# A change to a kernel

A Trainium2 kernel in raw Bass. Each change is traced through the code before it is run; then its result is given, and at the end why.

## The inputs

The reference program's inputs, by name, type and shape:

~~~text
x: float32 [8, 64, 512]
ctx_1024: float32 [8, 1601, 512]
mask_SxS2_ik0: int32 [64, 1601]
L0_xattn_Wq: float32 [512, 512]
L0_xattn_Wk: float32 [512, 512]
L0_xattn_Wv: float32 [512, 512]
L0_xattn_gru_wih: float32 [1536, 512]
L0_xattn_gru_whh: float32 [1536, 512]
L0_xattn_gru_bih: float32 [1536]
L0_xattn_gru_bhh: float32 [1536]
L0_xattn_slot_norm_w: float32 [512]
L0_xattn_input_norm_w: float32 [512]
L0_attn_ln_w: float32 [512]
L0_attn_ln_b: float32 [512]
L0_attn_A_log: float32 [512, 16]
L0_attn_B_mat: float32 [512, 16]
L0_attn_C_mat: float32 [512, 16]
L0_attn_D_vec: float32 [512]
L0_attn_out_w: float32 [512, 512]
L0_attn_out_b: float32 [512]
L0_attn_ln2_w: float32 [512]
L0_attn_ln2_b: float32 [512]
L0_attn_ffn1_w: float32 [2048, 512]
L0_attn_ffn1_b: float32 [2048]
L0_attn_ffn2_w: float32 [512, 2048]
L0_attn_ffn2_b: float32 [512]
L0_ffn_conv_w: float32 [512, 512, 3]
L0_ffn_conv_b: float32 [512]
L0_ffn_wqkv: float32 [1536, 512]
L0_ffn_bqkv: float32 [1536]
L0_ffn_wo: float32 [512, 512]
L0_ffn_bo: float32 [512]
L0_ffn_ln1_g: float32 [512]
L0_ffn_ln1_b: float32 [512]
L0_ffn_gate_w: float32 [512, 8]
L0_ffn_gate_b: float32 [8]
L0_ffn_w1: float32 [8, 512, 2048]
L0_ffn_b1: float32 [8, 2048]
L0_ffn_w2: float32 [8, 2048, 512]
L0_ffn_b2: float32 [8, 512]
L0_ffn_ln2_g: float32 [512]
L0_ffn_ln2_b: float32 [512]
L1_xattn_Wq: float32 [512, 512]
L1_xattn_bq: float32 [512]
L1_xattn_Wk: float32 [512, 512]
L1_xattn_bk: float32 [512]
L1_xattn_Wv: float32 [512, 512]
L1_xattn_bv: float32 [512]
L1_xattn_Wo: float32 [512, 512]
L1_xattn_bo: float32 [512]
L1_attn_Wq: float32 [512, 512]
L1_attn_bq: float32 [512]
L1_attn_Wk: float32 [512, 512]
L1_attn_bk: float32 [512]
L1_attn_Wv: float32 [512, 512]
L1_attn_bv: float32 [512]
L1_attn_Wo: float32 [512, 512]
L1_attn_bo: float32 [512]
L1_ffn_router_w: float32 [512, 8]
L1_ffn_w1: float32 [8, 512, 2048]
L1_ffn_w2: float32 [8, 2048, 512]
~~~

## The kernel

This version passes the check below. Parts that the changes do not touch are left out, as marked.

~~~python
import numpy as np
import concourse.bass as bass
from concourse import mybir
from contextlib import ExitStack, contextmanager
FP32, BF16, I32 = mybir.dt.float32, mybir.dt.bfloat16, mybir.dt.int32
FP32R = mybir.dt.float32r
ALU, ACT, AX = mybir.AluOpType, mybir.ActivationFunctionType, mybir.AxisListType
B, S, D = 8, 64, 512
T = B * S
P = 128
KC = D // P
M = 1601
# ... lines 13 to 16 left out
H, HD = 16, 32
# ... lines 18 to 47 left out
SQ = ["ident", "ones_d", "ones", "causal0", "causal1", "earlier", "rot"]
class Marks:
    def __init__(self):
        self.at, self.per = {}, {}
# ... lines 52 to 63 left out
        self.new.at[name] = self.new.at[other] if other else (self.own_key, self.count[self.own_key], self.inside)
    def done(self, name, back=0):
        key, n, loop = self.marks.at.get(name, (self.own_key, 1, None))
        per, reps = self.marks.per.get((loop, key), (0, 1))
        if loop is None:
            return self.sems[key], n
        if loop == self.inside:
            assert n - per * back >= 0, (name, n, per)
            return self.sems[key], n - per * back + self.i * per
        return self.sems[key], n + per * (reps - 1)
# ... lines 74 to 81 left out
        self.new.at[name] = (key, self.count[key], loop)
# ... lines 83 to 89 left out
        before = dict(self.count)
# ... lines 91 to 104 left out
def build(nc, marks, new, t, stages=(1, 2, 3, 4, 5, 6)):
    ctx = ExitStack()
    with ctx:
# ... lines 108 to 111 left out
        def part(name, of, k=0, n=D):
            return nc.alloc_sbuf_tensor_at(name, [P, KC, n], FP32R, offset=address[of] + round(4 * k * KC * D))
        X = sb("X", [P, KC, T])
        TS = [sb(f"T{k}", [P, KC, T]) for k in range(6)]
# ... lines 116 to 127 left out
        C = {n: sq[:, k, :] for k, n in enumerate(SQ)}
        vec = sb("vec", [P, NVEC])
        rows = sb("rows", [P, NROW])
        gw = sb("gw", [P, 2 * KC * E_ + HD - E_])
# ... lines 132 to 161 left out
        PS = ctx.enter_context(nc.psum_tensor("PS", [P, 8, 512], FP32))
        def v(name, c=0):
            k = VAT[name] + c
            return vec[:, k:k + 1]
# ... lines 166 to 173 left out
        if 1 in stages:
# ... lines 175 to 181 left out
        if 2 in stages:
            order += [(n, AT[n]) for n in ["s2.out"] + [f"s2.ffn{1 if x[0] == 'a' else 2}_{x[1]}" for x in EXPERT]]
        if 3 in stages:
            order += [(n, AT[n]) for n in SMALL if n.startswith("s3.")] + [("s3.moe", None)]
        for st in (4, 5):
            if st in stages:
                order += [(n, AT[n]) for n in SMALL if n.startswith(f"s{st}.")]
        if 6 in stages:
            order += [("s6.moe", None)]
        slot, before, place = {}, {}, 0
        last = [None] * RING
        for name, tile in order:
# ... lines 194 to 200 left out
            else:
                slot[name] = OWN_SLOT.get(name, place % RING)
# ... lines 203 to 205 left out
        before_wk_high = before.get("s4.wo")
        if 4 in stages:
            before["s4.wo"] = "s4.wk"
            if 5 in stages:
                before["s5.wq"] = "s4.wv"
# ... lines 211 to 215 left out
        if 6 in stages and 5 in stages:
            home6 = [(x, f"spare_loaded{k}", "s4.v3.3") for k, x in enumerate([RA4[1], RA4[2], RB4[2], probs6, SQ1[:, :, :]])]
            home6 += [(ring[slot[f"s5.{w}"]][:, :, :], f"weights_loaded{slot[f's5.{w}']}", f"s5.{w}.used") for w in ("wq", "wk", "wv")]
            home6 += [(RA4[0], "spare_loaded5", "s5.at.T3.3"), (ring[slot["s5.wo"]][:, :, :], f"weights_loaded{slot['s5.wo']}", "s5.wo.used")]
# ... lines 220 to 230 left out
        bank_reader = {}
        def linear_pe(pe, at, tag, terms, banks, outs, after=(), chunks=None):
            for due in at.last(*after):
                pe.wait_ge(*due)
            for n, oc in enumerate(outs):
                k = banks[n % len(banks)]
                if bank_reader.get(k):
# ... lines 238 to 254 left out
        def chunk_steps(name, suffix=""):
            return [f"{name}{c}{suffix}" for c in range(KC)]
        NTG = T // P
        MEAN, RSTD, RSTD2 = (rstd[:, k * P:(k + 1) * P] for k in range(3))
        def norm_var(pe, at, tag, squared):
            if bank_reader.get(6):
                pe.wait_ge(*at.done(bank_reader[6]))
            for c in range(KC):
                pe.wait_ge(*at.done(f"{tag}.square.{c}"))
                mm = pe.matmul(bank(6), C["ones_d"], squared[:, c, :], start=(c == 0), stop=(c == KC - 1))
            mm.then_inc(*at.step(f"{tag}.var"))
            bank_reader[6] = f"{tag}.root"
        def token_sums(pe, at, done, x, ready, cols):
            for c in range(KC):
                if c < len(ready):
                    pe.wait_ge(*at.done(ready[c]))
                for u in range(NTG):
                    mm = pe.matmul(PS[u * HD:(u + 1) * HD, 6, cols], C["ones_d"][:, 0:HD], x[:, c, u * P:(u + 1) * P],
                                   start=(c == 0), stop=(c == KC - 1))
            mm.then_inc(*at.step(done))
        def spread(k0):
            return PS[:, k0:k0 + NTG, 3 * P:4 * P]
        def by_group(a):
            return a.rearrange("p (u t) -> p u t", u=NTG)
        def spread_pe(pe, at, done, ready, x, k0):
            pe.wait_ge(*at.done(ready))
            for u in range(NTG):
                r = slice(u * HD, (u + 1) * HD)
                mm = pe.matmul(PS[:, k0 + u, 3 * P:4 * P], C["ident"][r, u * HD:u * HD + 1].broadcast_to([HD, P]), x[r, :], start=True, stop=True)
            mm.then_inc(*at.step(done))
        def norm_mean(pe, at, tag, x, after, k0=0):
            if bank_reader.get(6):
                pe.wait_ge(*at.done(bank_reader[6]))
            token_sums(pe, at, f"{tag}.mean", x, after, slice(0, P))
            for k in range(k0, k0 + NTG):
                if k != 6 and bank_reader.get(k):
                    pe.wait_ge(*at.done(bank_reader[k]))
            spread_pe(pe, at, f"{tag}.mean.all", f"{tag}.mean.out", MEAN, k0)
        def norm_squares(pe, at, tag, squared):
            token_sums(pe, at, f"{tag}.var", squared, [f"{tag}.square.{c}" for c in range(KC)], slice(P, 2 * P))
            bank_reader[6] = f"{tag}.root"
        def norm_scale(pe, at, tag, k0=0):
            spread_pe(pe, at, f"{tag}.scale", f"{tag}.inverse", RSTD2 if tag == "s2.ln1" else RSTD, k0)
            bank_reader.update({k0 + u: f"{tag}.done" for u in range(NTG)})
        constants = sq[:, :, :].rearrange("p a k -> p (a k)").bitcast(BF16)[:, 0:512]
        def turn_over(pe, at, n, k=7):
            pe.wait_ge(*at.done("idb"))
            if bank_reader.get(k):
# ... lines 303 to 314 stand in the diff
            act.activation(RSTD, PS[:, 6, P:2 * P], ACT.Sqrt, bias=v(eps)).then_inc(*at.step(f"{tag}.root"))
        def norm_act(act, at, tag, eps, xc):
            act.activation(unread[:, :], C["ident"][:, 0:1], ACT.Sqrt).then_inc(*at.step())
            for c in range(KC):
                act.wait_ge(*at.done(f"{tag}.centred.{c}"))
                act.activation(TS[5][:, c, :], xc[:, c, :], ACT.Square).then_inc(*at.step(f"{tag}.square.{c}"))
            norm_root(act, at, tag, eps)
        def norm_centre(dve, at, tag, x, xc, k0=0):
            dve.wait_ge(*at.done(f"{tag}.mean"))
            dve.tensor_copy(MEAN, PS[:, 6, 0:P]).then_inc(*at.step(f"{tag}.mean.out"))
            dve.wait_ge(*at.done(f"{tag}.mean.all"))
            for c in range(KC):
                dve.tensor_tensor(by_group(xc[:, c, :]), by_group(x[:, c, :]), spread(k0), ALU.subtract).then_inc(*at.step(f"{tag}.centred.{c}"))
        def norm_inverse(dve, at, tag):
            dve.wait_ge(*at.done(f"{tag}.root"))
            dve.reciprocal(RSTD, RSTD).then_inc(*at.step(f"{tag}.inverse"))
        def norm_apply(dve, at, tag, xc, y, w=None, b=None, k0=0, cs=range(KC)):
            dve.wait_ge(*at.done(f"{tag}.scale"))
            for c in cs:
                if w:
                    op = dve.scalar_tensor_tensor(out=by_group(y[:, c, :]), in0=by_group(xc[:, c, :]), scalar=v(w, c), in1=spread(k0),
                                                    op0=ALU.mult, op1=ALU.mult)
                else:
                    op = dve.tensor_tensor(by_group(y[:, c, :]), by_group(xc[:, c, :]), spread(k0), ALU.mult)
                op.then_inc(*at.step(f"{tag}.done.{c}"))
                if b:
                    dve.wait_ge(*at.own())
                    dve.tensor_scalar(y[:, c, :], y[:, c, :], v(b, c), None, ALU.add).then_inc(*at.step(f"{tag}.done.{c}"))
            at.same(f"{tag}.done")
        def norm_dve(dve, at, tag, x, y, w=None, b=None, xc=None, k0=0):
            norm_centre(dve, at, tag, x, xc, k0)
            norm_inverse(dve, at, tag)
            norm_apply(dve, at, tag, xc, y, w, b, k0)
# ... lines 348 to 452 left out
        def s1_pe(pe, at):
            def merged(j, kcs):
                g = GATES[j]
                for kc in kcs:
                    k = MBANK[j][kc]
                    if bank_reader.get(k):
# ... lines 459 to 469 left out
            def product(oc):
# ... lines 471 to 474 left out
                if bank_reader.get(k):
# ... lines 476 to 480 left out
            norm_mean(pe, at, "s1.ln", X, [], 2)
# ... lines 482 to 485 left out
            norm_scale(pe, at, "s1.ln", 2)
# ... lines 487 to 635 left out
        def s1_act(act, at):
            def product_out(oc):
                act.wait_ge(*at.done(f"s1.G.{oc}"))
                act.activation(wt("s1.0.G")[:, oc, :], bank(PBANK[oc]), ACT.Copy, scale=v("slot_w", oc)).then_inc(*at.step(f"s1.G.{oc}.out"))
            def merged_out(j, kcs):
                g = GATES[j]
                for kc in kcs:
# ... lines 643 to 647 left out
                    act.activation(SPARE[j][kc], bank(MBANK[j][kc]).rearrange("p (c k) -> p c k", c=KC), ACT.Copy,
                                   scale=v("in_w", kc)).then_inc(*at.step(f"s1.m{g}.{kc}.out"))
# ... lines 650 to 652 left out
            def q_out(L, oc):
                act.wait_ge(*at.done(f"{L}.q.{oc}"))
                act.activation(SN[:, oc, :], bank(oc), ACT.Copy, scale=inws[:, oc:oc + 1]).then_inc(*at.step(f"{L}.q.{oc}.out"))
# ... lines 656 to 666 left out
            act.activation(unread[:, :], C["ident"][:, 0:1], ACT.Sqrt).then_inc(*at.step())
# ... lines 668 to 676 left out
            for it in range(3):
                L = f"s1.{it}"
                if it:
                    act.activation(unread[:, :], C["ident"][:, 0:1], ACT.Sqrt).then_inc(*at.step())
# ... lines 681 to 759 left out
                for c in range(KC):
                    act.activation(SNH[:, c, :], UP[:, c, :], ACT.Copy).then_inc(*at.step(f"{L}.update.high{c}"))
# ... lines 762 to 779 left out
        CONV_DVE = 2
        CONV_PE = range(CONV_DVE, KC)
# ... lines 782 to 790 left out
        def diagonals_act(act, at, which):
            act.wait_ge(*at.done("s2.response"))
            for n in which:
# ... lines 794 to 796 left out
                for j in range(g * LAGS, (g + 1) * LAGS):
                    act.activation(diag(c, j), C["ident"], ACT.Copy, scale=kconv[:, c, j:j + 1]).then_inc(*at.step(f"s2.diag.{c}.{g}"))
        def response_dve(dve, at):
            dve.wait_ge(*at.done("s2.powers"))
            dve.tensor_reduce(kconv[:, :, :].rearrange("p c j -> p j c"), pw, AX.X, ALU.add).then_inc(*at.step())
            dve.wait_ge(*at.own())
            dve.tensor_tensor(kconv[:, :, 0:1], kconv[:, :, 0:1], vec[:, VAT["D"]:VAT["D"] + 4].unsqueeze(2), ALU.add).then_inc(*at.step("s2.response"))
            dve.wait_ge(*at.own())
        def s1_dve(dve, at):
# ... lines 806 to 831 left out
            def spread(a, mt):
                return a[:, 0:2 * mt].unsqueeze(2).broadcast_to([P, 2 * mt, S])
            for it in range(3):
# ... lines 835 to 845 left out
                def shifted(b, h):
# ... lines 847 to 853 left out
                    dve.tensor_reduce(mx[:, 0:2 * mt], grouped(x), AX.X, ALU.max).then_inc(*at.step())
                    dve.wait_ge(*at.own())
                    dve.tensor_tensor(grouped(x), grouped(x), spread(mx, mt), ALU.subtract).then_inc(*at.step(f"{L}.sub{h}.{b}"))
                def below_maxima(b, h):
# ... lines 858 to 861 left out
                    dve.tensor_reduce(mx[:, 0:2 * mt], raw, AX.X, ALU.max).then_inc(*at.step())
                    dve.wait_ge(*at.own())
                    dve.tensor_tensor(grouped(x), raw, spread(mx, mt), ALU.subtract).then_inc(*at.step(f"{L}.st{h}.{b}"))
# ... lines 865 to 869 left out
                def weights(b, h):
# ... lines 871 to 873 left out
                    dve.tensor_reduce(sm[:, 0:2 * mt], grouped(x), AX.X, ALU.add).then_inc(*at.step())
# ... lines 875 to 885 left out
                    dve.tensor_tensor(grouped(x), grouped(x), spread(sm, mt), ALU.mult).then_inc(*at.step(f"{L}.ar{h}.{b}"))
# ... lines 887 to 945 left out
                for c in range(KC):
                    dve.wait_ge(*at.done(f"{L}.update.high{c}"))
                    dve.tensor_tensor(SNL[:, c, :], UP[:, c, :], SNH[:, c, :].bitcast(FP32), ALU.subtract).then_inc(*at.step(f"{L}.update.low{c}"))
# ... lines 949 to 960 left out
                if it == 2 and 2 in stages:
                    response_dve(dve, at)
                low(5)
                for c in range(KC):
                    dve.wait_ge(*at.done(f"{L}.n.{c}"))
                    dve.tensor_tensor(RG[:, c, :], SL[:, c, :], UP[:, c, :], ALU.subtract).then_inc(*at.step())
                    if it == 2:
                        dve.tensor_tensor(X[:, c, :], X[:, c, :], UP[:, c, :], ALU.add).then_inc(*at.step())
                for c in range(KC):
# ... lines 970 to 973 left out
                    if it == 2:
                        dve.tensor_tensor(X[:, c, :], X[:, c, :], RG[:, c, :], ALU.add).then_inc(*at.step(f"x1.{c}"))
                    else:
                        dve.tensor_tensor(SL[:, c, :], UP[:, c, :], RG[:, c, :], ALU.add).then_inc(*at.step(f"{L}.sl.{c}"))
                at.same(f"{L}.sl", None if it < 2 else "x1.3")
            at.same("x1")
        def high_at(k):
            return WH[2] if k == 0 else WH[k % 2]
        def expert_pe(pe, at, tag, w, ahead=None, between=None, turned={}):
# ... lines 983 to 995 left out
            def output(s, k):
                pe.wait_ge(*at.done(w(k) + ".low"))
                for oc in range(KC):
                    if s == 0 and bank_reader.get(4 + oc):
# ... lines 1000 to 1017 left out
            bank_reader.update({k: f"{tag}.h3.{k}.out" for k in range(4)})
        def expert_high(act, at, w, k, ahead=None):
# ... lines 1020 to 1029 left out
        def expert_act(act, at, tag, w, func, bias, raw, made, ahead=None, w_ahead=None, between=None):
# ... lines 1031 to 1054 left out
        def expert_dve(dve, at, tag, w, raw, made, between=None):
# ... lines 1056 to 1076 left out
        R2, N2, Y2 = TS[0], TS[1], TS[2]
        xn, y = (a[:, :, :].rearrange("p c (b s) -> p c b s", b=B) for a in (N2, Y2))
        def FFN(k):
            return f"s2.ffn{1 if EXPERT[k][0] == 'a' else 2}_{EXPERT[k][1]}"
        def s2_pool(pool, at):
            pool.wait_ge(*at.done("s2.decay"))
            pool.tensor_tensor(pw[:, 0], abc[:, 1], abc[:, 2], ALU.mult).then_inc(*at.step())
            for j in range(1, S):
                pool.wait_ge(*at.own())
                pool.tensor_tensor(pw[:, j], pw[:, j - 1], abc[:, 0], ALU.mult).then_inc(*at.step("s2.powers"))
            expert_low(pool, at, FFN, 0)
        def s2_pe(pe, at):
            norm_mean(pe, at, "s2.ln", X, chunk_steps("x1.") if 1 in stages else ["x"])
            turn_over(pe, at, 5)
            norm_squares(pe, at, "s2.ln", TS[5])
            turn_over(pe, at, 14)
# ... lines 1093 to 1102 stand in the diff
                y = bank(c).rearrange("p (b s) -> p b s", b=B)
                for j in range(S):
                    if j % LAGS == 0:
                        pe.wait_ge(*at.done(f"s2.diag.{c}.{j // LAGS}"))
                    mm = pe.matmul(y[:, pe_from[c]:B, j:S], diag(c, j), xn[:, c, pe_from[c]:B, 0:S - j], start=(j == 0), stop=(j == S - 1))
# ... lines 1108 to 1111 left out
            for n, c in enumerate((2, 3, 0, 1)):
                pe.wait_ge(*at.done(f"s2.silu.{c}"))
                for oc in range(KC):
                    if n == 0 and oc == 3:
                        pe.wait_ge(*at.done("s2.silu.3"))
                    elif n == 0 and bank_reader.get(oc):
# ... lines 1118 to 1123 left out
            norm_pe(pe, at, "s2.ln2", R2, chunk_steps("s2.out.", ".out"), 22)
# ... lines 1125 to 1127 left out
        def s2_act(act, at):
            if 1 not in stages:
                diagonals_act(act, at, range(EARLY))
            norm_act(act, at, "s2.ln", "eps5", R2)
            act.wait_ge(*at.done("s2.ln1.var"))
            act.activation(RSTD2, RSTD2, ACT.Sqrt, bias=v("eps5")).then_inc(*at.step("s2.ln1.root"))
            diagonals_act(act, at, range(EARLY, len(lag_groups)))
            for c in CONV_PE:
# ... lines 1136 to 1142 left out
            expert_high(act, at, FFN, 0)
            norm_act(act, at, "s2.ln2", "eps5", N2)
            split_act(act, at, "s2", N2, "s2.ln2.done", "ln2_b")
            expert_act(act, at, "s2.ffn", FFN, ACT.Gelu, lambda k: v("ffn1_b", k), TS[3], 1)
        def s2_dve(dve, at):
            if 1 not in stages:
                response_dve(dve, at)
            norm_centre(dve, at, "s2.ln", X, R2)
            norm_inverse(dve, at, "s2.ln")
            dve.wait_ge(*at.own())
            dve.tensor_tensor(RSTD2, RSTD, RSTD, ALU.mult).then_inc(*at.step())
            dve.wait_ge(*at.own())
            dve.tensor_tensor(RSTD2, RSTD2, PS[:, 6, P:2 * P], ALU.mult).then_inc(*at.step("s2.ln1.var"))
            dve.wait_ge(*at.done("s2.ln1.root"))
# ... lines 1157 to 1163 stand in the diff
            for j in range(1, S):
                for c, b0, b1 in dve_shares:
                    dve.wait_ge(sems["vector_done"], at.count["vector_done"] - len(dve_shares) + 1)
                    dve.scalar_tensor_tensor(out=y[:, c, b0:b1, j:S], in0=xn[:, c, b0:b1, 0:S - j], scalar=kconv[:, c, j:j + 1],
                                                 in1=y[:, c, b0:b1, j:S], op0=ALU.mult, op1=ALU.add).then_inc(*at.step("s2.conv"))
            norm_apply(dve, at, "s2.ln", R2, R2, k0=4)
            for c in range(KC):
                dve.wait_ge(*at.done(f"s2.out.{c}"))
                dve.wait_ge(*at.own())
                dve.scalar_tensor_tensor(out=R2[:, c, :], in0=bank(c), scalar=v("out_b", c), in1=R2[:, c, :],
# ... lines 1174 to 1176 left out
            norm_dve(dve, at, "s2.ln2", R2, N2, w="ln2_w", xc=N2)
            split_dve(dve, at, "s2", N2, "ln2_b")
            for c in range(KC):
                dve.tensor_tensor(X[:, c, :], X[:, c, :], R2[:, c, :], ALU.add).then_inc(*at.step())
            expert_dve(dve, at, "s2.ffn", FFN, TS[3], 1)
            for c in range(KC):
                dve.wait_ge(*at.done(f"s2.ffn.y{c}"))
                dve.wait_ge(*at.own())
                dve.scalar_tensor_tensor(out=X[:, c, :], in0=bank(4 + c), scalar=v("ffn2_b", c), in1=X[:, c, :],
# ... lines 1186 to 1197 left out
        def scores_pe(pe, at, tag, Q, K, bp):
            if bp:
                pe.wait_ge(*at.done(f"{tag}.raw{bp - 1}"))
            else:
                for k in range(G):
                    if bank_reader.get(k):
                        pe.wait_ge(*at.done(bank_reader[k]))
            for g in range(KC):
                for a in range(G):
                    r = slice(a * HD, (a + 1) * HD)
# ... lines 1208 to 1211 left out
            if bp == NBP - 1:
                bank_reader.update({k: f"{tag}.raw{bp}" for k in range(G)})
        def values_of(pe, at, tag, V, bp):
            for g in range(KC):
# ... lines 1216 to 1218 left out
                if bank_reader.get(k):
                    pe.wait_ge(*at.done(bank_reader[k]))
                for a in range(G):
                    mm = pe.transpose(PS[:, k, a * P:(a + 1) * P], probs[bp % 2][:, G * a + g, :], C["ident"])
                mm.then_inc(*at.step(f"{tag}.T{bp}.{g}"))
                bank_reader[k] = f"{tag}.T{bp}.{g}.out"
            if bank_reader.get(7):
                pe.wait_ge(*at.done(bank_reader[7]))
            for g in range(KC):
                pe.wait_ge(*at.done(f"{tag}.T{bp}.{g}.out"))
                for a in range(G):
                    h = G * g + a
                    mm = pe.matmul(PS[a * HD:(a + 1) * HD, 7, g * P:(g + 1) * P], V[:, bp, h * HD:(h + 1) * HD],
# ... lines 1232 to 1234 left out
        def attn_act(act, at, tag):
            def exps(bp):
                act.wait_ge(*at.done(f"{tag}.sub{bp}"))
                act.activation(raw5[bp % 2], raw5[bp % 2], ACT.Exp, scale=HD ** -0.5).then_inc(*at.step(f"{tag}.exp{bp}"))
# ... lines 1239 to 1248 left out
        def attn_dve(dve, at, tag, O, mask, values):
            def maxima(bp):
# ... lines 1251 to 1255 left out
                if mask:
                    dve.tensor_tensor(x.rearrange("p (a g) k -> p a (g k)", a=G), PS[:, 0:G, 0:KC * S],
                                      causal.rearrange("p g k -> p (g k)").unsqueeze(1).broadcast_to([P, G, KC * S]), ALU.add).then_inc(*at.step(f"{tag}.raw{bp}"))
                    dve.wait_ge(*at.own())
                    dve.tensor_reduce(m, x, AX.X, ALU.max).then_inc(*at.step())
                    dve.wait_ge(*at.own())
                    dve.tensor_tensor(x, x, m.unsqueeze(2).broadcast_to([P, H, S]), ALU.subtract).then_inc(*at.step(f"{tag}.sub{bp}"))
                    return
                dve.tensor_reduce(m.rearrange("p (a g) -> p a g", a=G), ps, AX.X, ALU.max).then_inc(*at.step())
                dve.wait_ge(*at.own())
                dve.tensor_tensor(x.rearrange("p (a g) k -> p a g k", a=G), ps,
                                  m.rearrange("p (a g) -> p a g", a=G).unsqueeze(3).broadcast_to([P, G, KC, S]), ALU.subtract).then_inc(*at.step(f"{tag}.sub{bp}"))
                at.same(f"{tag}.raw{bp}", f"{tag}.sub{bp}")
            def normalise(bp):
                x, sm = raw5[bp % 2], sums[bp % 2]
                dve.wait_ge(*at.done(f"{tag}.exp{bp}"))
                dve.tensor_reduce(sm, x, AX.X, ALU.add).then_inc(*at.step())
# ... lines 1273 to 1279 left out
                for u in (0, 1):
                    r = slice(u * S, (u + 1) * S)
                    dve.tensor_tensor(probs[bp % 2][r, :, r], x[r, :, :], sm[r, :].unsqueeze(2).broadcast_to([S, H, S]), ALU.mult).then_inc(*at.step(f"{tag}.p{bp}"))
# ... lines 1283 to 1296 left out
        def values_pe(pe, at, tag, w, x, banks, tts=range(T // P)):
            for tt in tts:
                k = banks[tt % len(banks)]
                if bank_reader.get(k):
# ... lines 1301 to 1309 left out
        def values_dve(dve, at, tag, V, bias, banks, tts=range(T // P)):
# ... lines 1311 to 1336 left out
        def gate_turn_pe(pe, at, tag, k):
            pe.wait_ge(*at.done(f"{tag}.sums.out"))
            pe.transpose(PS[:, k, P:2 * P], MEAN, C["ident"]).then_inc(*at.step(f"{tag}.logits"))
# ... lines 1340 to 1348 left out
        def gate_dve(dve, at, tag, bias, k):
            bc = lambda a: a.unsqueeze(2).broadcast_to([P, 4, E_])
            dve.wait_ge(*at.done(f"{tag}.logits"))
            dve.tensor_tensor(ga, gate_logits(k), row(bias, E_).unsqueeze(1).broadcast_to([P, 4, E_]), ALU.add).then_inc(*at.step(f"{tag}.logits.out"))
            dve.wait_ge(*at.own())
            dve.tensor_reduce(gst[:, 0:4], ga, AX.X, ALU.max).then_inc(*at.step())
# ... lines 1355 to 1357 left out
            dve.tensor_reduce(gst[:, 4:8], ga, AX.X, ALU.add).then_inc(*at.step())
# ... lines 1359 to 1370 left out
        def linear3_pe(pe, at, tag, w, banks):
            pe.wait_ge(*at.done(w + ".low"))
            for oc in range(KC):
                if bank_reader.get(banks[oc]):
                    pe.wait_ge(*at.done(bank_reader[banks[oc]]))
                for c in range(KC):
                    if oc == 0:
                        pe.wait_ge(*at.done(f"s3.x3.low{c}"))
# ... lines 1379 to 1382 left out
        def s3_pool(pool, at):
# ... lines 1384 to 1398 left out
            pool.dma_start(PB, gates_out.unsqueeze(0).broadcast_to([P, E_, T])).then_inc(*at.load("gates_spread", "s3.pb"))
            for i in range(1, E_):
                expert_low(pool, at, MOE(i), 0)
        def s3_pe(pe, at):
# ... lines 1403 to 1450 left out
            def gates_turned():
                pe.wait_ge(*at.done("s3.moe0.h1.3.out"))
                pe.wait_ge(*at.done("s3.g.probs"))
                for tt in range(4):
                    mm = pe.transpose(PS[0:E_, 3, tt * P:(tt + 1) * P], ga[:, tt, :], C["ident"])
                mm.then_inc(*at.step("s3.gT"))
            pe.wait_ge(*at.done("s3.split"))
            for i in range(E_):
                expert_pe(pe, at, f"s3.moe{i}", MOE(i), f"s3.moe{i - 1}" if i else None,
                          {0: lambda: gate_pe(pe, at, "s3.g", X3, 0, chunk_steps("s3.x4."), 4), 1: lambda: gate_turn_pe(pe, at, "s3.g", 4), 2: gates_turned} if i == 0 else None, {} if i else {(2, 3): "s3.gT.out"})
            norm_pe(pe, at, "s3.ln2", X3, chunk_steps("s3.x5."), 22)
        def s3_act(act, at):
# ... lines 1463 to 1479 left out
            norm_act(act, at, "s3.ln1", "eps5", X3)
            split_act(act, at, "s3", X3, "s3.ln1.done", "ln1_b")
# ... lines 1482 to 1489 left out
        def s3_dve(dve, at):
# ... lines 1491 to 1494 left out
            norm_centre(dve, at, "s3.ln", X, TS[0])
            norm_inverse(dve, at, "s3.ln")
            dve.wait_ge(*at.done("s3.ln.scale"))
            for c in range(KC):
                dve.tensor_tensor(by_group(TS[0][:, c, :]), by_group(TS[0][:, c, :]), spread(4), ALU.mult).then_inc(*at.step(f"s3.ln.done.{c}"))
# ... lines 1500 to 1503 left out
            for c in range(KC):
                dve.wait_ge(*at.done(f"s3.cv.{c}.out"))
                dve.tensor_tensor(X3L[:, c, :], X3[:, c, :], X3H[:, c, :].bitcast(FP32), ALU.subtract).then_inc(*at.step(f"s3.x3.low{c}"))
# ... lines 1507 to 1513 left out
            norm_dve(dve, at, "s3.ln1", X3, X3, w="ln1_g", xc=X3)
# ... lines 1515 to 1538 left out
            norm_dve(dve, at, "s3.ln2", X3, acc, w="ln2_g", b="ln2b3", xc=X3)
            dve.wait_ge(*at.own())
            for c in range(KC):
                dve.tensor_tensor(X[:, c, :], X[:, c, :], acc[:, c, :], ALU.add).then_inc(*at.step(f"x3.{c}"))
            at.same("x3")
        KT = RC[:, 0:KC * MP].rearrange("p (g m) -> p g m", g=KC)
        VT = RB[:, 0:MT * D].rearrange("p (m d) -> p m d", d=D)
        N4, Q4, O4 = TS[0], TS[2], TS[3]
# ... lines 1547 to 1563 left out
        INV = kconv[:, 2:4, :].rearrange("p a (r d) -> p a r d", d=HD)
# ... lines 1565 to 1572 left out
        SCALE = HD ** -0.5
        W4 = {}
        if 4 in stages:
# ... lines 1576 to 1588 left out
        def s4_pool(pool, at):
            if 3 in stages:
# ... lines 1591 to 1593 left out
            for b in range(B):
# ... lines 1595 to 1603 left out
                pool.wait_ge(*at.own())
                pool.tensor_tensor(CL[0][:, :, :], CT[0][:, :, :], CH[0][:, :, :].bitcast(FP32), ALU.subtract).then_inc(*at.step(f"{N}.low0"))
                m0, mt = HALF[1]
                if b:
# ... lines 1608 to 1614 stand in the diff
                if h and oc == KC - 1:
                    return wrapped[:, c, :]
                return w[:, c, oc * P + h * S:(oc + 1) * P + h * S]
            def keys(b, h, ns=range(8)):
# ... lines 1619 to 1662 left out
            def scores(b, g, h):
# ... lines 1664 to 1668 left out
                for p in (0, 1):
                    if g or h:
                        pe.wait_ge(*at.done(f"{N}.m{g}.0.{p}" if h else f"{N}.m{g - 1}.1.{p}"))
                    for late, m in enumerate(scored(h)):
                        for u in (0, 1):
                            block = 4 * (g // 2) + 2 * u + g % 2
                            place = (block - late) % 8
                            r = slice(place % 2 * S + p * HD, place % 2 * S + (p + 1) * HD)
# ... lines 1677 to 1679 left out
            def transposes(b, g, *pieces):
                N = f"s4.{b}"
                for i in pieces:
# ... lines 1683 to 1695 left out
                    for j, (m, q) in enumerate(PIECES[i]):
                        mm = pe.transpose(PS[:, TBANK[s % 3], j * P:(j + 1) * P], prob[2 * (g % 2) + q][:, m * P:(m + 1) * P], C["ident"])
# ... lines 1698 to 1700 left out
            def values(b, g, *ks):
                N = f"s4.{b}"
                for k in ks:
# ... lines 1704 to 1707 left out
                    for m in VPARTS[k]:
                        for a in range(G):
                            q, r = divmod(a, 2)
                            f = head4(g, q, r) * HD
                            i, j = TURNED_AT[m, q]
                            mm = pe.matmul(PS[a * HD:(a + 1) * HD, 6, 0:S], VT[:, m, f:f + HD], turned_at(g, i)[:, j * P + r * S:j * P + (r + 1) * S],
# ... lines 1714 to 1748 left out
            bank_reader.update({k: f"{N}.m3.1.{k // 2}" for k in range(4)})
            bank_reader.update({4: f"{N}.t{BLOCKS - 1}.out", 5: f"{N}.t{BLOCKS - 3}.out", 6: f"{N}.o3.out", 7: f"{N}.t{BLOCKS - 2}.out"})
            linear_pe(pe, at, "s4.wo_", [("s4.wo", O4)], (0, 1, 2, 3), range(KC), [f"{N}.o3.out"])
# ... lines 1752 to 1756 left out
        def s4_act(act, at):
# ... lines 1758 to 1777 left out
            def exps(b, g, q):
# ... lines 1779 to 1781 left out
                act.activation(x, x, ACT.Exp, bias=least4[g % 2][q][:, 1:2], scale=-1.0,
# ... lines 1783 to 1814 left out
        def s4_dve(dve, at):
            dve.wait_ge(*at.done("mask"))
            if 1 in stages:
                dve.wait_ge(*at.done("x1"))
            dve.tensor_scalar(keep, PR[:, 0, :].bitcast(I32), 0, None, ALU.not_equal).then_inc(*at.step())
            dve.wait_ge(*at.own())
# ... lines 1821 to 1827 stand in the diff
            dve.wait_ge(*at.own())
            for to, of in zip(WRAP, W4["wk"]):
                dve.tensor_copy(to[:, :, 0:S], of[:, :, D - S:D].bitcast(FP32)).then_inc(*at.step())
                dve.tensor_copy(to[:, :, S:P], of[:, :, 0:S].bitcast(FP32)).then_inc(*at.step("s4.wrapped"))
            for c in range(KC):
                dve.wait_ge(*at.done(f"s4.q.{c}.out"))
            def maxima(b, g, h):
                N, a = f"s4.{b}", g % 2
                for p in (0, 1):
# ... lines 1837 to 1840 left out
                    dve.tensor_tensor_reduce(out=scored_of(prob[2 * a + p], far[2 * a + p], h), in0=PS[:, 2 * p:2 * p + 2, 0:SW], in1=scored_of(maskneg, farmask, h),
                                             scale=-SCALE, scalar=low[:, 0:1] if h else 3e38, op0=ALU.add, op1=ALU.min,
                                             accum_out=low[:, h:h + 1]).then_inc(*at.step(f"{N}.m{g}.{h}.{p}"))
            def inverse(b, g):
# ... lines 1845 to 1849 left out
                for u in (0, 1):
                    r = slice(u * S, (u + 1) * S)
                    dve.reciprocal(INV[r, :, u, :], total4[g % 2][r, :].unsqueeze(2).broadcast_to([S, 2, HD])).then_inc(*at.step(f"s4.{b}.inv{g}"))
# ... lines 1853 to 1869 left out
            for b in range(B):
# ... lines 1871 to 1884 left out
                for g in range(KC):
# ... lines 1886 to 1892 left out
                    inverse(b, g)
# ... lines 1894 to 1902 left out
            for c in range(KC):
                dve.wait_ge(*at.done(f"s4.wo_.{c}"))
                dve.scalar_tensor_tensor(out=X[:, c, :], in0=bank(c), scalar=v("bo4", c), in1=X[:, c, :],
                                             op0=ALU.add, op1=ALU.add).then_inc(*at.step(f"s4.wo_.{c}.out"))
            at.same("x4", "s4.wo_.3.out")
        N5, Q5, K5, V5, O5 = TS[0], TS[1], TS[2], TS[3], TS[4]
        trig = RC[:, 4200:4200 + 2 * T].rearrange("p (a s) -> p a s", a=2)
        def rotate_pe(pe, at, tag, x, of, cs, k0):
            for c in cs:
                pe.wait_ge(*at.done(f"{of}.{c}.out"))
                if bank_reader.get(k0 + c):
                    pe.wait_ge(*at.done(bank_reader[k0 + c]))
                pe.matmul(bank(k0 + c), C["rot"], x[:, c, :], start=True, stop=True).then_inc(*at.step(f"{tag}.{c}"))
                bank_reader[k0 + c] = f"{tag}.{c}.out"
# ... lines 1917 to 1923 left out
        def s5_pool(pool, at):
            if 4 in stages:
                pool.wait_ge(*at.done("s4.S3.1.1"))
            pool.dma_start(trig, t["trig"]).then_inc(*at.load("mask_loaded", "trig"))
            if 4 in stages:
# ... lines 1929 to 1935 stand in the diff
                rotate_pe(pe, at, "s5.qr", Q5, "s5.q", (c,), 0)
            for c in range(KC):
                rotate_pe(pe, at, "s5.kr", K5, "s5.k", (c,), 4)
                values_pe(pe, at, "s5.v", "s5.wv", N5, (0, 1, 2, 3), range(c, c + 1))
            pe.wait_ge(*at.done("s5.kr.done"))
            scores_pe(pe, at, "s5.at", Q5, K5, 0)
            scores_pe(pe, at, "s5.at", Q5, K5, 1)
            scores_pe(pe, at, "s5.at", Q5, K5, 2)
            for bp in range(NBP):
                values_of(pe, at, "s5.at", V5, bp)
                if bp + 3 < NBP:
                    scores_pe(pe, at, "s5.at", Q5, K5, bp + 3)
            linear_pe(pe, at, "s5.o", [("s5.wo", O5)], (0, 1, 2, 3), range(KC), ["s5.at.O3.out"])
        def s5_act(act, at):
            norm_act(act, at, "s5.ln", "eps5", N5)
            linear_out(act, at, "s5.q", (0, 1, 2, 3), range(KC), lambda ps, c: act.activation(Q5[:, c, :], ps, ACT.Identity, bias=v("bq5", c)))
# ... lines 1952 to 1958 stand in the diff
            values_dve(dve, at, "s5.v", V5, "bv5", (0, 1, 2, 3))
            attn_dve(dve, at, "s5.at", O5, True, lambda bp: None)
            for c in range(KC):
                dve.wait_ge(*at.done(f"s5.o.{c}"))
                dve.scalar_tensor_tensor(out=X[:, c, :], in0=bank(c), scalar=v("bo5", c), in1=X[:, c, :],
                                             op0=ALU.add, op1=ALU.add).then_inc(*at.step(f"s5.o.{c}.out"))
            at.same("x5", "s5.o.3.out")
# ... lines 1966 to 1980 left out
        def s6_pe(pe, at):
            norm_pe(pe, at, "s6.ln", X, chunk_steps("s5.o.", ".out") if 5 in stages else ["x"])
            def tokens_turned(tt):
                k = 4 + tt
                if bank_reader.get(k):
                    pe.wait_ge(*at.done(bank_reader[k]))
                for c in range(KC):
                    mm = pe.transpose(PS[:, k, c * P:(c + 1) * P], N6[:, c, tt * P:(tt + 1) * P], C["ident"])
                mm.then_inc(*at.step(f"s6.xt{tt}"))
                bank_reader[k] = f"s6.xf{tt}"
            gate_pe(pe, at, "s6.g", N6, 1, chunk_steps("s6.ln.done."), 0)
# ... lines 1992 to 1995 left out
            turn_over(pe, at, 14, 1)
            pe.wait_ge(*at.done("s6.onehot"))
            pe.matmul(POS6, C["earlier"], oh, start=True, stop=False)
            mm = pe.matmul(POS6, C["ones"], ahead6, start=False, stop=True)
            mm.then_inc(*at.step("s6.pos"))
            turn_over(pe, at, 8, 1)
            pe.wait_ge(*at.done("s6.pos.out"))
            for k in (1, 2, 3):
                if bank_reader.get(k):
# ... lines 2005 to 2019 left out
            def hidden(i, cs):
                j, s = divmod(i, FS)
                if cs[0] == 0:
# ... lines 2023 to 2026 left out
                for c in cs:
# ... lines 2028 to 2033 left out
                if cs[-1] == KC - 1:
# ... lines 2035 to 2037 left out
            def hidden_turned(i):
# ... lines 2039 to 2041 left out
                for c in range(KC):
                    mm = pe.transpose(PS[:, 2 + i % 2, c * P:(c + 1) * P], HS[i % 2][:, c * P:(c + 1) * P], C["ident"])
# ... lines 2044 to 2058 left out
            def choice_turned(j):
                k = side_bank()
                pe.wait_ge(*at.done("s6.selg"))
                for tt in range(4):
                    mm = pe.transpose(PS[:, k, tt * P:(tt + 1) * P], SELG[:, tt, j * P:(j + 1) * P], C["ident"])
# ... lines 2064 to 2108 left out
        def s6_dve(dve, at):
            dve.memset(ahead6[:, 0, :], 0.0).then_inc(*at.step())
            norm_dve(dve, at, "s6.ln", X, N6, xc=N6)
# ... lines 2112 to 2117 left out
            dve.tensor_reduce(gst[:, 0:4], ga, AX.X, ALU.max).then_inc(*at.step())
# ... lines 2119 to 2123 left out
            dve.tensor_reduce(idx6, val, AX.X, ALU.min).then_inc(*at.step())
# ... lines 2125 to 2137 left out
            dve.tensor_reduce(pos6, val, AX.X, ALU.add).then_inc(*at.step())
# ... lines 2139 to 2147 left out
            dve.tensor_reduce(gst[:, 4:8], ga, AX.X, ALU.add).then_inc(*at.step())
# ... lines 2149 to 2156 left out
            def add_part(j):
                for dc in range(KC):
# ... lines 2159 to 2161 left out
                    dve.tensor_tensor(X[:, dc, :], X[:, dc, :], bank(5 + (4 + 4 * j + dc) % 3), ALU.add).then_inc(*at.step(f"s6.part{j}.{dc}.out"))
# ... lines 2163 to 2174 left out
        def _(sync):
# ... lines 2176 to 2211 left out
            for c in range(KC):
                sync.wait_ge(*at.done(f"s6.part{E_ // 2 - 1}.{c}.out"))
                sync.dma_start(t["out"][:, c, :], X[:, c, :]).then_inc(*at.load("out_stored", "stored"))
# ... lines 2215 to 2226 left out
        def _(act):
            at = Steps(sems, "scalar_done", marks, new)
            act.wait_ge(*at.done("x"))
            act.activation(rstd[:, 2 * P:2 * P + 1], C["ident"][:, 0:1], ACT.Copy).then_inc(*at.step(by=AHEAD))
# ... lines 2231 to 2234 left out
        def _(pe):
# ... lines 2236 to 2238 left out
            pe.matmul(bank(7, 1), C["ident"], C["ident"][:, 0:1], start=True, stop=True).then_inc(*at.step(by=AHEAD))
# ... lines 2240 to 2243 left out
        def _(dve):
            at = Steps(sems, "vector_done", marks, new)
            dve.wait_ge(*at.done("x"))
            dve.tensor_copy(idb[:, :], C["ident"]).then_inc(*at.step("idb", AHEAD))
# ... lines 2248 to 2253 left out
def layout(i):
# ... lines 2255 to 2267 left out
    by_group = f("L1_xattn_Wo").reshape(2, 2, 2, 2, HD, D).transpose(0, 2, 3, 1, 4, 5).reshape(D, D)
# ... lines 2269 to 2271 left out
    src = dict(slot_w=g + "slot_norm_w", in_w=g + "input_norm_w", bih=g + "gru_bih", bhh=g + "gru_bhh", ln_w=a0 + "ln_w",
               ln_b=a0 + "ln_b", D=a0 + "D_vec", out_b=a0 + "out_b", ln2_w=a0 + "ln2_w", ln2_b=a0 + "ln2_b",
# ... lines 2274 to 2321 left out
~~~

## The check

Each version is built for the chip and then run in the instruction-level simulator with its race detector on. The run must end, and the outputs must be finite and agree with the reference within bounds. A version can fail by a data race, a semaphore race, a deadlock, NaN or inf, wrong values, a read of memory that it has not written, or a refusal by the build. The simulator fills memory that was never written with NaN and refuses most reads of bytes that still belong to an earlier tile.

## Change 1, to the kernel above

~~~diff
--- before.py
+++ after.py
@@ -303,12 +303,12 @@
                 pe.wait_ge(*at.done(bank_reader[k]))
             for _ in range(n):
                 pe.matmul(bank(k), idb[:, :], constants, start=True, stop=True)
-        def norm_pe(pe, at, tag, x, after, n=10):
-            norm_mean(pe, at, tag, x, after)
+        def norm_pe(pe, at, tag, x, after, n=10, k0=0):
+            norm_mean(pe, at, tag, x, after, k0)
             turn_over(pe, at, 5)
             norm_squares(pe, at, tag, TS[5])
             turn_over(pe, at, 5)
-            norm_scale(pe, at, tag)
+            norm_scale(pe, at, tag, k0)
             turn_over(pe, at, n)
         def norm_root(act, at, tag, eps):
             act.wait_ge(*at.done(f"{tag}.var"))
@@ -1093,10 +1093,13 @@
             for k in range(4, 8):
                 if k != 6 and bank_reader.get(k):
                     pe.wait_ge(*at.done(bank_reader[k]))
-            norm_scale(pe, at, "s2.ln1")
-            spread_pe(pe, at, "s2.ln.scale", "s2.ln.inverse", RSTD, 4)
-            bank_reader.update({k: "s2.ln.done" for k in range(4, 8)})
+            norm_scale(pe, at, "s2.ln1", 4)
+            turn_over(pe, at, 5, 0)
             for c in CONV_PE:
+                if c == CONV_PE[1]:
+                    pe.wait_ge(*at.done("s2.ln1.done"))
+                    spread_pe(pe, at, "s2.ln.scale", "s2.ln.inverse", RSTD, 4)
+                    bank_reader.update({k: "s2.ln.done" for k in range(4, 8)})
                 pe.wait_ge(*at.done(f"s2.ln1.done.{c}"))
                 if bank_reader.get(c):
                     pe.wait_ge(*at.done(bank_reader[c]))
@@ -1157,7 +1160,7 @@
             dve.reciprocal(RSTD2, RSTD2).then_inc(*at.step())
             dve.wait_ge(*at.own())
             dve.tensor_tensor(RSTD2, RSTD2, RSTD, ALU.mult).then_inc(*at.step("s2.ln1.inverse"))
-            norm_apply(dve, at, "s2.ln1", R2, N2, "ln_w", "ln_b", cs=(2, 3, 0, 1))
+            norm_apply(dve, at, "s2.ln1", R2, N2, "ln_w", "ln_b", k0=4, cs=(2, 3, 0, 1))
             dve.wait_ge(*at.own())
             for c, b0, b1 in dve_shares:
                 dve.tensor_scalar(Y2[:, c, b0 * S:b1 * S], N2[:, c, b0 * S:b1 * S], kconv[:, c, 0:1], None, ALU.mult).then_inc(*at.step("s2.conv"))
@@ -1608,7 +1611,7 @@
                     pool.wait_ge(*at.done(f"{L}.t{BLOCKS - 1}"))
                 pool.dma_start(CT[1][:, :, :], t["ctxT"][b, :, :, m0 * P:(m0 + mt) * P]).then_inc(*at.load("ctxT_loaded01", f"{N}.ct1"))
         def s4_pe(pe, at):
-            norm_pe(pe, at, "s4.ln", X, chunk_steps("x3.") if 3 in stages else ["x"])
+            norm_pe(pe, at, "s4.ln", X, chunk_steps("x3.") if 3 in stages else ["x"], 7, 2)
             linear_pe(pe, at, "s4.q", [("s4.wq", N4)], (0, 1, 2, 3), range(KC), chunks="s4.ln.done")
             (wkh, wkl), (wvh, wvl) = W4["wk"], W4["wv"]
             def key_columns(w, wrapped, c, oc, h):
@@ -1821,7 +1824,7 @@
             dve.tensor_scalar(maskneg[:, :], keep, -NEG, NEG, ALU.mult, ALU.add).then_inc(*at.step())
             dve.tensor_reduce(flag, keep, AX.X, ALU.max).then_inc(*at.step("s4.flag"))
             dve.tensor_tensor(FOLD, C["ident"][:, 0:S], C["ident"][:, S:P], ALU.add).then_inc(*at.step("s4.fold"))
-            norm_dve(dve, at, "s4.ln", X, N4, xc=N4)
+            norm_dve(dve, at, "s4.ln", X, N4, xc=N4, k0=2)
             for w in ("wk", "wv"):
                 dve.wait_ge(*at.done(f"s4.{w}.high"))
                 dve.tensor_tensor(W4[w][1][:, :, :], wt(f"s4.{w}")[:, :, :], W4[w][0][:, :, :].bitcast(FP32), ALU.subtract).then_inc(*at.step(f"s4.{w}.low"))
@@ -1929,7 +1932,7 @@
                 pool.wait_ge(*at.done("s4.v3.3"))
             attn_pool(pool, at, "s5.at")
         def s5_pe(pe, at):
-            norm_pe(pe, at, "s5.ln", X, chunk_steps("s4.wo_.", ".out") if 4 in stages else ["x"])
+            norm_pe(pe, at, "s5.ln", X, chunk_steps("s4.wo_.", ".out") if 4 in stages else ["x"], 7, 2)
             linear_pe(pe, at, "s5.q", [("s5.wq", N5)], (0, 1, 2, 3), range(KC), chunks="s5.ln.done")
             for c in range(KC):
                 linear_pe(pe, at, "s5.k", [("s5.wk", N5)], (4 + c,), (c,))
@@ -1952,7 +1955,7 @@
             linear_out(act, at, "s5.k", (4, 5, 6, 7), range(KC), lambda ps, c: act.activation(K5[:, c, :], ps, ACT.Identity, bias=v("bk5", c)))
             attn_act(act, at, "s5.at")
         def s5_dve(dve, at):
-            norm_dve(dve, at, "s5.ln", X, N5, xc=N5)
+            norm_dve(dve, at, "s5.ln", X, N5, xc=N5, k0=2)
             dve.wait_ge(*at.done("trig"))
             rotate_dve(dve, at, "s5.qr", Q5, TS[4], (0, 1, 2, 3))
             rotate_dve(dve, at, "s5.kr", K5, TS[5], (4, 5, 6, 7))
~~~

### Trace

1. The diff, hunk by hunk.
 - `norm_pe` gains `k0=0`, passed to `norm_mean` and `norm_scale`.
 - `s2_pe`: the `s2.ln1` scale moves from PSUM banks 0..3 to 4..7. `turn_over(pe, at, 5, 0)` writes bank 0. The `s2.ln.scale` spread into banks 4..7 moves inside the `CONV_PE` loop, behind a wait on `s2.ln1.done`.
 - `s2_dve`: `norm_apply("s2.ln1", ...)` reads at `k0=4`.
 - `s4_pe` and `s4_dve`: the spread moves to banks 2..5, and the last turn-over count becomes 7.
 - `s5_pe` and `s5_dve`: the same as s4.

2. Signature and operands. `norm_pe(..., 7, 2)` binds n=7, k0=2. The callers with 22 and the default caller in `s6_pe` keep k0=0. `spread(2)` is `PS[:, 2:6, 384:512]` and `spread(4)` is `PS[:, 4:8, 384:512]`, both inside the 8 banks. `turn_over(pe, at, 5, 0)` binds n=5, k=0; its matmul writes 512 fp32 columns, one bank. TensorE and VectorE are legal users of PSUM.

3. Do writer and reader agree on banks? In s2 the mean goes to k0=0 and `norm_centre(dve, at, "s2.ln", X, R2)` reads k0=0. The ln1 scale is at 4 on both sides. `s2.ln` is written at 4 and read by `norm_apply(..., k0=4)`. In s4 and s5, `norm_dve(..., k0=2)` passes k0 to both centre and apply, and `norm_pe` passes it to both mean and scale. All agree.

4. s2, first write of banks 4..7: is an earlier reader still active? The loop `for k in range(4, 8): if k != 6 and bank_reader.get(k)` waits for 4, 5 and 7. Bank 6 holds the variance, which ACT reads for `s2.ln.root` and DVE reads again in `RSTD2, RSTD2, PS[:, 6, P:2 * P]`. `spread_pe` waits for `s2.ln1.inverse`, a DVE step after that read; DVE had itself waited for `s2.ln.root` in `norm_inverse`. Both reads of bank 6 are finished. The `start=True` there clears has_written bits, but no group is open in bank 6. Closed.

5. s2, bank 0 turn-over. `bank_reader[0..3]` is no longer set to `s2.ln1.done`, so these entries are stale. Could the turn-over overwrite the mean that DVE still reads from bank 0? `spread_pe` has just made PE wait for `s2.ln1.inverse`, and the four `s2.ln.centred` reads precede it on DVE. ln1 no longer reads banks 0..3. Nothing reads the junk: the output groups write bank 0 later on the same PE queue, and the Trainium skill's page on PSUM states that matmuls start and complete in program order. Closed.

6. Conv, first trip c=2. The old wait through `bank_reader[2]` covered all of `s2.ln1.done`; now only `s2.ln1.done.2` remains. Is that enough? The matmul reads `xn[:, c, ...]`, chunk 2 only. In `norm_apply` with `b`, the name `done.2` is stepped twice and the mark keeps the second, the bias add. DVE continues with chunks 3, 0, 1, which are other bytes of N2, while reading banks 4..7; PE writes bank 2. No shared bank, no shared bytes.

7. Conv, last trip c=3. `CONV_PE[1]` of range(2, 4) is 3, so the branch runs once. PE waits for `s2.ln1.done`, placed by `at.same` after the last of cs=(2, 3, 0, 1), so every DVE read of banks 4..7 for ln1 is over before `s2.ln.scale` overwrites them. Does RSTD survive until this later read? The next writer is `norm_root` of `s2.ln2`, which waits for a `s2.ln2.var` issued later by PE. It does.

8. Can that wait deadlock? DVE reaches `s2.ln1.done` after `s2.ln1.scale`, issued before the conv, and needs no silu or conv step. DVE then runs its own conv and waits for `s2.ln.scale`, which needs `s2.ln1.done` and the earlier `s2.ln.inverse` and follows PE's conv 2. PE's conv 2 needs `s2.diag` marks from ACT, whose printed waits are `s2.response` and `s2.ln1.root`, neither after the moved spread. No cycle on the printed lines; 794 to 796 are left out.

9. Output groups. For n=0, oc=0 and 1 use stale readers whose real last reads were covered in step 5. Bank 2 is read by silu, and `s2.silu.2` is waited for at n=0; bank 3 has the explicit `s2.silu.3` wait. Banks 4..7 carry `s2.ln.done` afterwards, as before.

10. s4 mean into banks 2..5. `norm_mean` waits for `bank_reader` of 2, 3, 4, 5. If the entries for 4 and 5 were old, would expert reads still be ordered? `token_sums` waits for `x3.c`, DVE steps at the very end of s3, after `s3.ln2`, whose input `s3.x5.c` consumes the experts' results. Ordered through DVE. The squares go to bank 6 and turn-overs to bank 7, outside 2..5. The scale then overwrites the mean only after `s4.ln.inverse`, hence after the centring reads.

11. `s4.q` in banks 0..3. Banks 0 and 1 keep `s3.ln2.done`, correct since nothing used them in s4.ln. Banks 2 and 3 wait for `s4.ln.done`. While DVE applies the norm from 2..5, PE can fill only bank 0 of the `s4.q` banks. Banks 4 and 5 hold the scale too: could later value work overwrite it early? Banks 2 and 3 could not be filled without `s4.ln.done`, and value work follows on the same queue.

12. s5. The mean spread waits for `s4.wo_.2.out`, `s4.wo_.3.out` and the two turned-block readers of 4 and 5. `s5.q` waits for `s5.ln.done` at banks 2 and 3; `s5.k` at 4 and 5 finds the same name. Banks 0 and 1 have `s4.wo_` readers, already awaited as the norm's inputs.

13. Row tiles: `spread_pe` sends row slice u to bank k0+u, four different banks, and the neighbouring matmuls go to banks 0, 2, 3, 6 or 7. For k0=4, the next write is bank 0 or 3. After a k0=2 spread in s4 or s5 it is 7. Within a spread, no two row tiles meet in one bank.

14. Weighing. No fault was found. The riskiest new access is the overwrite of banks 4..7 by `s2.ln.scale`, closed by `pe.wait_ge(*at.done("s2.ln1.done"))`; next is bank 0 with its stale reader, closed by the wait for `s2.ln1.inverse`. The forecast is that the version passes.

Verdict before the run: it passes the check (chance of passing: 91 in 100).

### Result

The version passed the check. It also gave the right result on a Trainium2 chip.

## Why change 1 passed

A near version was refused by the build:

~~~text
AssertionError: scalar_tensor_tensor: in1 lowers to [[4096, 128], [2048, 2], [512, 2], [1, 128]], which has 3 free dimensions of more than one element; the compiler back end takes at most two besides the partition dimension (contiguous dimensions merge: slice or rearrange the operand so that they do, or issue one scalar_tensor_tensor per outer index) (the compiler back end: "ScalarTensorTensor instruction requires 2D or 3D inputs")
  line 2251, in build: @block.vector
  line 2258, in _: part(dve, at)
  line 1168, in s2_dve: norm_apply(dve, at, "s2.ln1", R2, N2, "ln_w", "ln_b", k0=APART, cs=(2, 3, 0, 1))
[cut]
~~~

From that version to this one (the hunks that bear on the fault; 3 others are left out):

~~~diff
--- before.py
+++ after.py
@@ -273,12 +273,7 @@
                                    start=(c == 0), stop=(c == KC - 1))
             mm.then_inc(*at.step(done))
-        APART = (0, 1, 4, 5)
         def spread(k0):
-            if k0 == APART:
-                return PS[:, :, :].rearrange("p (a b) n -> p a b n", b=4)[:, :, 0:2, 3 * P:4 * P]
             return PS[:, k0:k0 + NTG, 3 * P:4 * P]
-        def by_group(a, k0=0):
-            if k0 == APART:
-                return a.rearrange("p (v w t) -> p v w t", v=2, t=P)
+        def by_group(a):
             return a.rearrange("p (u t) -> p u t", u=NTG)
         def spread_pe(pe, at, done, ready, x, k0):
@@ -338,5 +333,5 @@
             for c in cs:
                 if w:
-                    op = dve.scalar_tensor_tensor(out=by_group(y[:, c, :], k0), in0=by_group(xc[:, c, :], k0), scalar=v(w, c), in1=spread(k0),
+                    op = dve.scalar_tensor_tensor(out=by_group(y[:, c, :]), in0=by_group(xc[:, c, :]), scalar=v(w, c), in1=spread(k0),
                                                     op0=ALU.mult, op1=ALU.mult)
                 else:
@@ -1092,13 +1087,13 @@
             expert_low(pool, at, FFN, 0)
         def s2_pe(pe, at):
-            norm_mean(pe, at, "s2.ln", X, chunk_steps("x1.") if 1 in stages else ["x"], 2)
+            norm_mean(pe, at, "s2.ln", X, chunk_steps("x1.") if 1 in stages else ["x"])
             turn_over(pe, at, 5)
             norm_squares(pe, at, "s2.ln", TS[5])
             turn_over(pe, at, 14)
-            for k in APART:
-                if bank_reader.get(k):
+            for k in range(4, 8):
+                if k != 6 and bank_reader.get(k):
                     pe.wait_ge(*at.done(bank_reader[k]))
-            norm_scale(pe, at, "s2.ln1", APART)
-            turn_over(pe, at, 5)
+            norm_scale(pe, at, "s2.ln1", 4)
+            turn_over(pe, at, 5, 0)
             for c in CONV_PE:
                 if c == CONV_PE[1]:
@@ -1166,5 +1161,5 @@
             dve.wait_ge(*at.own())
             dve.tensor_tensor(RSTD2, RSTD2, RSTD, ALU.mult).then_inc(*at.step("s2.ln1.inverse"))
-            norm_apply(dve, at, "s2.ln1", R2, N2, "ln_w", "ln_b", k0=APART, cs=(2, 3, 0, 1))
+            norm_apply(dve, at, "s2.ln1", R2, N2, "ln_w", "ln_b", k0=4, cs=(2, 3, 0, 1))
             dve.wait_ge(*at.own())
             for c, b0, b1 in dve_shares:
~~~

The rule comes from the message: a `scalar_tensor_tensor` operand may have at most two free dimensions of more than one element after contiguous dimensions merge.

Operand shape: the ln1 apply passes `in1=spread(k0)`, and `return PS[:, k0:k0 + NTG, 3 * P:4 * P]` with `k0=4` gives four banks of step 512 and 128 elements of step 1, two free dimensions. The near version kept the scale in banks 0, 1, 4 and 5. Its `"p (a b) n -> p a b n"` view steps 2048 between pairs and 512 within, with the 128 columns a third dimension, as the message's `[2048, 2], [512, 2], [1, 128]` shows. Four consecutive banks need one step only.

That choice makes ordering the riskiest place. Banks 4..7 hold the ln1 scale, while PE already runs the first convolution chunk, and then the `s2.ln` scale. `pe.wait_ge(*at.done("s2.ln1.done"))` holds the second spread until all four ln1 chunks have been read. Bank 0's turn-over follows `s2.ln1.inverse`, which DVE steps after the four centring reads of the mean. Bank 6's variance was read before that same step.

The near run stopped at the build, so it shows only the shape limit. No run without the `s2.ln1.done` wait is shown.

The trace in hindsight. The forecast was right. One detail of step 8 is false: ACT steps `s2.ln1.root` and does not wait for it. Its printed waits in `s2_act` up to the diagonals are `s2.ln.centred.{c}`, `s2.ln.var`, `s2.ln1.var` and `s2.response`; none of them comes after the moved spread, so the step's conclusion stands. Step 7 decided it: `CONV_PE[1]` is 3, the wait on `s2.ln1.done` runs once, and RSTD lives on until `s2.ln2`. Steps 4 and 5 close banks 6 and 0. Step 2 counted banks and engines but not the free dimensions of the `scalar_tensor_tensor` operand, the limit that stopped the near version; here there are two. Step 13 does not mention that `turn_over(pe, at, 14)` writes bank 7 shortly before the u=3 spread does. Step 8 left the unseen diagonal lines open, and the pass settles that no deadlock arises there. Steps 9 and 12 rest partly on left-out lines for the bank readers.

To carry over. When a broadcast scale is moved to other PSUM banks, count the free dimensions of the view that `scalar_tensor_tensor` reads, and check that the next overwrite of those banks waits for the last chunk's read.
